# A change to a kernel

A Trainium2 kernel in raw Bass. Each change is traced through the code before it is run; then its result is given, and at the end why.

## The inputs

From the reference program:

~~~python
kernel_name = 'mk_macaron_d2_jaxref_r8_4ea749'
~~~

The reference program's inputs, by name, type and shape:

~~~text
L0_attn_x: float32 [8, 256, 128]
L0_attn_time_decay: float32 [128]
L0_attn_time_first: float32 [128]
L0_attn_W_tm: float32 [128, 384]
L0_attn_g1: float32 [128]
L0_attn_b1: float32 [128]
L0_attn_tmk: float32 [1, 1, 128]
L0_attn_tmv: float32 [1, 1, 128]
L0_attn_tmr: float32 [1, 1, 128]
L0_attn_W_cm: float32 [128, 512]
L0_attn_W_cp: float32 [512, 128]
L0_attn_g2: float32 [128]
L0_attn_b2: float32 [128]
L0_attn_cmk: float32 [1, 1, 128]
L0_attn_cmr: float32 [1, 1, 128]
L0_ffn_w_router: float32 [128, 8]
L0_ffn_fc1_w: float32 [8, 128, 256]
L0_ffn_fc2_w: float32 [8, 128, 128]
L0_ffn_gate_w: float32 [128, 256]
L0_ffn_up_w: float32 [128, 256]
L0_ffn_down_w: float32 [256, 128]
L1_attn_W_in: float32 [256, 128]
L1_attn_W_dt: float32 [16, 128]
L1_attn_b_dt: float32 [16]
L1_attn_W_B: float32 [1024, 128]
L1_attn_W_C: float32 [1024, 128]
L1_attn_W_out: float32 [128, 128]
L1_attn_A_log: float32 [16]
L1_ffn_w12: float32 [8, 256, 128]
L1_ffn_w3: float32 [8, 128, 128]
L1_ffn_shared_w1: float32 [512, 128]
L1_ffn_shared_w2: float32 [512, 128]
L1_ffn_shared_w3: float32 [128, 512]
L1_ffn_router_w: float32 [8, 128]
L1_ffn_expert_bias: float32 [8]
~~~

## The kernel

This version passes the check below. Parts that the changes do not touch are left out, as marked.

~~~python
from contextlib import ExitStack
import concourse.bass as bass
from concourse import mybir
ALU = mybir.AluOpType
ACT = mybir.ActivationFunctionType
AX = mybir.AxisListType
F32 = mybir.dt.float32
F32R = mybir.dt.float32r
BF16 = mybir.dt.bfloat16
U32 = mybir.dt.uint32
P = 128
BATCH, SEQ = 8, 256
TOKENS = BATCH * SEQ
TILES = TOKENS // P
BT = 4
BLK = BT * P
NBLK = TILES // BT
# ... lines 18 to 22 left out
        self.sem = sem
        self.base = 0
    def at(self, value):
        least = value if isinstance(value, int) else value.min_val
        assert least + self.base > 0
        return value + self.base
# ... lines 29 to 44 left out
    def load(self, sp, some=slice(None)):
# ... lines 46 to 61 left out
def three_pass(pe, out, weights, moving, start, stop):
    pe.matmul(out, weights[0], moving[0], start=start, stop=False)
    pe.matmul(out, weights[0], moving[1], start=False, stop=False)
    return pe.matmul(out, weights[1], moving[0], start=False, stop=stop)
# ... lines 66 to 69 left out
def ffn_stream(nc, tag, counts, spare, sb, ps, x, xt, consts, kinds, gate_dram, norm, loads=(), splits=(), out_dram=None, entry=None, begun=0, tail=None, heads=None, opening=None):
# ... lines 71 to 96 left out
        S, U = kind(n).shared, kind(n).units
# ... lines 98 to 119 left out
    with ExitStack() as ctx:
# ... lines 121 to 146 left out
        ps_t, ps_l = entry["banks"] if entry else [ctx.enter_context(ps(f"{tag}_ps_{n}", [P, BLK], F32)) for n in "tl"]
# ... lines 148 to 154 left out
        def by_tile(bank):
            return bank[:].rearrange("p (t h) -> p t h", h=HEADS)
# ... lines 157 to 159 left out
        def _(pe):
# ... lines 161 to 163 left out
            def up(n, u):
# ... lines 165 to 171 left out
                three_pass(pe, ps_a[:, u % 2], [t[:, unit(n, u), 0] for t in w.up], xs, True, True).then_inc(c["a"].sem, 1)
                pe.wait_ge(c["p1"].sem, c["p1"].at(g - 1))
                three_pass(pe, ps_b[:, u % 2], [t[:, unit(n, u), 1] for t in w.up], xs, True, True).then_inc(c["b"].sem, 1)
# ... lines 175 to 183 left out
            def turn_x(n):
# ... lines 185 to 190 left out
                last.then_inc(c["xt"].sem, 1)
            def route(n):
# ... lines 193 to 195 left out
                three_pass(pe, ps_l[0:EXPERTS, :], [t[:] for t in kind(n).w.router], xs, True, True).then_inc(c["lg"].sem, 1)
# ... lines 197 to 286 left out
        def _(act):
# ... lines 288 to 300 left out
            def high_x(n):
                act.wait_ge(c["xt"].sem, c["xt"].at(n + 1))
                nc.scalar.copy(xhi[:, cols(n)], ps_t[:]).then_inc(c["xhi"].sem, 1)
            def take_logits(n):
                act.wait_ge(c["lg"].sem, c["lg"].at(n + 1))
                nc.scalar.copy(logits_t[:], ps_l[0:EXPERTS, :]).then_inc(c["lgs"].sem, 1)
# ... lines 307 to 386 left out
        def _(dve):
# ... lines 388 to 416 left out
            def normal(n):
                dve.wait_ge(c["moments"].sem, c["moments"].at(n + 1))
                dve.wait_ge(c["rstd"].sem, c["rstd"].at(n + 1))
                dve.wait_ge(c["xt"].sem, c["xt"].at(n))
# ... lines 421 to 429 left out
            def choose(n):
# ... lines 431 to 433 left out
                else:
# ... lines 435 to 438 left out
                    nc.vector.tensor_tensor(key[:], score[:], kind(n).bias[:].unsqueeze(1).broadcast_to([P, BT, EXPERTS]),
# ... lines 440 to 451 left out
                nc.vector.tensor_tensor(hot[:], rank[:].unsqueeze(1).broadcast_to([P, 2, BT, EXPERTS]),
                                        topi[:, :, 0:2].rearrange("p j k -> p k j").unsqueeze(3).broadcast_to(
                                            [P, 2, BT, EXPERTS]), ALU.is_equal).then_inc(c["hot"].sem, 1)
            def add_out(n):
                dve.wait_ge(c["ot"].sem, c["ot"].at(n + 1))
                xb = x[:, bass.ts(n % NBLK, BT)]
                nc.vector.scalar_tensor_tensor(out=xb, in0=ps_o[:].rearrange("p (j c) -> p j c", j=BT), scalar=0.5,
                                               in1=xb, op0=ALU.mult, op1=ALU.add).then_inc(c["out"].sem, 1)
            def body(n):
                U = kind(n).units
                for p in range(U):
# ... lines 463 to 477 left out
                        measure(n + 3)
                    if heads and n == BLOCKS - 1:
                        if p == 5:
                            measure(BLOCKS + 2)
                        if p == 8:
# ... lines 483 to 489 stand in the diff
                            low_x(BLOCKS + 2)
                            heads.step_sizes(dve, 0, 0, BT)
                            heads.split_sums(dve, 0, 0, BT)
                    if heads and (n, p) == (BLOCKS - 2, 9):
                        heads.masks(dve)
# ... lines 495 to 502 left out
            def next_stage(n, p):
                if (n, p) in NEXT_STATS:
                    next_stats(NEXT_STATS[n, p])
                if (n, p) == (TAIL - 1, 2):
                    prepare_vectors(nc, dve, c, entry["vec"])
                if (n, p) == (TAIL, 0):
                    prepare_diagonals(nc, dve, c, entry["vec"], consts, entry)
# ... lines 510 to 638 left out
        def _(sp):
            def rows(n, between=None):
                part = n % NBLK
                sp.wait_ge(c["gts"].sem, c["gts"].at(n + 1))
                sp.dma_start(gate_dram[bass.ts(part, EXPERTS * BT)], gates_t[:]).then_inc(c["stored"].sem, 16)
                sp.wait_ge(c["stored"].sem, c["stored"].at(n * 16 + 16))
                sp.sem_inc(c["store"].sem, 1)
                for e in range(EXPERTS):
# ... lines 647 to 652 left out
                    sp.dma_start(gate_row[:, e % ROWS], source.broadcast_to([P, BLK])).then_inc(c[f"row{e % ROWS}"].sem, 16)
            def store(n):
                if out_dram is None or n < BLOCKS - NBLK:
                    return
                some = bass.ts(n % NBLK, BT)
                sp.wait_ge(c["out"].sem, c["out"].at(n + 1))
                sp.dma_start(out_dram[:, some], x[:, some]).then_inc(c["io"].sem, 16)
            if opening:
                own, source, vectors = opening
                def take(k, some):
                    sp.dma_start(x[:, some], source[:, some]).then_inc(c[f"x{k}"].sem, 16)
# ... lines 664 to 702 left out
        last = nc.vector.bn_stats(entry["stats"][:, j], x[:, j])
# ... lines 704 to 706 left out
        last = nc.vector.bn_aggr(entry["mom"][:, j], entry["stats"][:, j])
    return last
def scale_norms(nc, pool, c, consts, entry, m):
    G = nc.gpsimd
    some = slice(BT * m, BT * (m + 1))
# ... lines 712 to 720 left out
    G.tensor_tensor(r[:, 5:7], r[:, 2:4], r[:, 4:5].broadcast_to([P, 2, BT]), ALU.mult).then_inc(c["r_rs"].sem, 1)
# ... lines 722 to 725 left out
        last = nc.scalar.activation(entry[dst][m][:, j], x[:, m * BT + j], ACT.Identity, bias=r[:, bias, j:j + 1],
                                    scale=r[:, scale, j:j + 1])
# ... lines 728 to 737 left out
    V = nc.vector
    dve.wait_ge(c["rw_raw"].sem, c["rw_raw"].at(v["landed"]))
    for dst, src in (("omk", "tmk"), ("omv", "tmv"), ("omr", "tmr"), ("omck", "cmk"), ("omcr", "cmr")):
        last = V.tensor_scalar(v[dst], v[src], -1.0, 1.0, ALU.mult, ALU.add)
# ... lines 742 to 748 left out
    V = nc.vector
# ... lines 750 to 753 left out
def rwkv_phase(nc, counts, spare, sb, ps, x, xt, consts, w, v, entry, norm):
# ... lines 755 to 759 left out
    with ExitStack() as ctx:
# ... lines 761 to 770 left out
        sums, aa = (tiles(n, [P, 1 + BLK]) for n in ("sums", "aa"))
# ... lines 772 to 792 left out
        def _(pe):
# ... lines 794 to 819 left out
                pe.wait_ge(c["r_g"].sem, c["r_g"].at(m + 1))
# ... lines 821 to 843 left out
            def turn_out(m):
                h = m % 2
                pe.wait_ge(c["r_gate"].sem, c["r_gate"].at(m + 1))
                for j in range(BT):
                    b, s = j // 2, j % 2
                    part = grown[2][:, bass.ts(j, P)]
# ... lines 850 to 852 left out
            def head_turn(m):
# ... lines 854 to 857 left out
                last.then_inc(c["xt"].sem, 1)
# ... lines 859 to 927 left out
        def _(act):
            A = nc.scalar.activation
# ... lines 930 to 942 left out
            def take_z(m):
# ... lines 944 to 947 left out
                A(zf[h][:], val_bank(m)[:], ACT.Identity, bias=v["b1"], scale=v["g1"]).then_inc(c["r_zf"].sem, 1)
            def decays(m):
                h = m % 2
                act.wait_ge(c["r_low"].sem, c["r_low"].at(m + 1))
                A(t1[h][:], t1[h][:], ACT.Exp)
                A(t2[h][:], t2[h][:], ACT.Exp, scale=-1.0).then_inc(c["r_d"].sem, 1)
            def logs(m):
                h = m % 2
                act.wait_ge(c["r_S"].sem, c["r_S"].at(m + 1))
                A(sums[h][:, 1:1 + BLK], sums[h][:, 1:1 + BLK], ACT.Ln).then_inc(c["r_ln"].sem, 1)
            def factors(m):
# ... lines 959 to 961 left out
                A(t2[h][:], t2[h][:], ACT.Exp, scale=-1.0).then_inc(c["r_e"].sem, 1)
            def thresh(m):
# ... lines 964 to 967 left out
                A(th[h][:], gam[h][:], ACT.Tanh, bias=v["nuwh"], scale=0.5).then_inc(c["r_th"].sem, 1)
            def receive(m):
# ... lines 970 to 973 left out
                A(gate_of(m), mixed[4][:], ACT.Tanh, scale=0.5).then_inc(c["r_tr"].sem, 1)
            def shifted_k(m):
# ... lines 976 to 979 left out
                A(seqs(xpk[h][:]), prev(x2[h]), ACT.Copy, scale=v["omck"]).then_inc(c["r_xk"].sem, 1)
            def shifted_r(m):
# ... lines 982 to 985 left out
                A(seqs(xpr[h][:]), prev(x2[h]), ACT.Copy, scale=v["omcr"]).then_inc(c["r_xr"].sem, 1)
# ... lines 987 to 995 left out
            def take_z2(m):
# ... lines 997 to 1001 left out
                A(zf2[h][:], val_bank(m)[:], ACT.Identity, bias=v["b2"], scale=v["g2"]).then_inc(c["r_zf2"].sem, 1)
            def receive2(m):
                h = m % 2
                act.wait_ge(c["r_rr"].sem, c["r_rr"].at(m + 1))
                A(xpr[h][:], xpr[h][:], ACT.Tanh, scale=0.5).then_inc(c["r_tr2"].sem, 1)
            def head_high(m):
                act.wait_ge(c["xt"].sem, c["xt"].at(m + 1))
                nc.scalar.copy(xt[0][:, bass.ts(m, BLK)], mixed[4][:]).then_inc(c["xhi"].sem, 1)
# ... lines 1010 to 1062 left out
        def _(dve):
# ... lines 1064 to 1081 left out
                                       op0=ALU.add, op1=ALU.subtract).then_inc(c["r_g"].sem, 1)
            def parts(m):
                h = m % 2
                dve.wait_ge(c["r_g"].sem, c["r_g"].at(m + 1))
                V.tensor_scalar(t1[h][:], gam[h][:], 0.0, None, ALU.min)
                V.tensor_scalar(t2[h][:], gam[h][:], 0.0, None, ALU.max).then_inc(c["r_low"].sem, 1)
            def total(m):
                h = m % 2
                dve.wait_ge(c["r_d"].sem, c["r_d"].at(m + 1))
                V.tensor_tensor_scan(sums[h][:, 1:1 + BLK], t1[h][:], t2[h][:], 0.0, ALU.mult, ALU.add).then_inc(c["r_S"].sem, 1)
            def lead2(m):
                h = m % 2
                dve.wait_ge(c["r_ln"].sem, c["r_ln"].at(m + 1))
                V.tensor_tensor(gam[h][:], gam[h][:], sums[h][:, 0:BLK], ALU.add).then_inc(c["r_g2"].sem, 1)
# ... lines 1096 to 1200 left out
            def head_low(m):
                dve.wait_ge(c["xhi"].sem, c["xhi"].at(m + 1))
                some = bass.ts(m, BLK)
                V.tensor_tensor(xt[1][:, some], mixed[4][:], xt[0][:, some].bitcast(F32), ALU.subtract).then_inc(c["xlo"].sem, 1)
# ... lines 1205 to 1355 left out
HEADS, STATE, HEAD_DIM = 16, 64, 8
MAMBA_SEMS = ("m_pu m_first m_th m_st m_mom m_c m_rs m_tok m_t m_xh m_xl m_pj m_u m_na m_ex m_ln m_dt m_dA m_dh m_dl m_zs m_sum m_ee "
              "m_bc m_bh m_mask m_grid m_cut m_rest m_wide m_C m_H m_T m_mv m_D m_cap m_E m_CB m_off m_read m_xp m_xd m_Y m_yc m_sel m_yo m_yb m_yt m_yT m_yh m_yl m_ow "
              "m_out m_sl").split()
SPENT = (RWKV_SEMS + [None] * len(MAMBA_SEMS))[:len(MAMBA_SEMS)]
class MambaHead:
    def __init__(self, sb, nc, counts, w_dt, vec, u, xt, ident):
        self.nc, self.c, self.w_dt, self.vec, self.u, self.xt, self.ident = nc, counts, w_dt, vec, u, xt, ident
        self.exp_a = sb("mb_expa", [P, HEADS], F32)
        self.na = sb("mb_na", [P, TILES, HEADS], F32)
        self.grid = sb("mb_grid", [P, TILES, HEADS], F32)
        self.cut = sb("mb_cut", [P, 2, TILES * HEADS], F32)
        self.cut_p = [sb("mb_cut" + p, [P, 2, TILES * HEADS], F32R) for p in ("hi", "lo")]
        self.gt_f, self.le_f, self.later = (sb("mb_" + n, [P, P], F32) for n in ("gt_f", "le_f", "later"))
        self.gt, self.le = (sb("mb_" + n, [P, P], F32R) for n in ("gt", "le"))
        self.odd, self.even, self.minus_odd, self.minus_low = (sb("mb_" + n, [P, 1], F32)
                                                               for n in ("odd", "even", "minus_odd", "minus_low"))
        self.own = sb("mb_own", [P, 4], F32)
    def steps(self, pe, a, b, bank):
# ... lines 1375 to 1388 stand in the diff
        if part == 0:
            A(self.exp_a[:], self.vec["a_log"][:], ACT.Exp)
        A(some, some, ACT.Exp).then_inc(c["m_ex"].sem, 1)
        act.wait_ge(c["m_ex"].sem, c["m_ex"].at(part + 1))
        A(some, some, ACT.Ln, bias=1.0).then_inc(c["m_ln"].sem, 1)
    def step_sizes(self, dve, part, a, b):
        c, V, u, na = self.c, self.nc.vector, self.u[:, a:b], self.na[:, a:b]
        dve.wait_ge(c["m_ln"].sem, c["m_ln"].at(part + 1))
        V.scalar_tensor_tensor(out=u, in0=u, scalar=0.0, in1=na, op0=ALU.max, op1=ALU.add).then_inc(c["m_dt"].sem, 1)
        dve.wait_ge(c["m_dt"].sem, c["m_dt"].at(part + 1))
        V.scalar_tensor_tensor(out=na, in0=u, scalar=-1.0, in1=self.exp_a[:].unsqueeze(1).broadcast_to([P, b - a, HEADS]),
                               op0=ALU.mult, op1=ALU.mult).then_inc(c["m_dA"].sem, 1)
    def split_sums(self, dve, part, a, b):
        c, V = self.c, self.nc.vector
        FLOOR, GRID = -128.0, 24576.0
        flat = self.na[:, a:b].rearrange("p t h -> p (t h)")
        grid = self.grid[:, a:b].rearrange("p t h -> p (t h)")
        cut, cut_hi, cut_lo = (t[:, :, a * HEADS:b * HEADS] for t in (self.cut, *self.cut_p))
        dve.wait_ge(c["m_dA"].sem, c["m_dA"].at(part + 1))
        V.tensor_scalar(grid, flat, FLOOR, GRID, ALU.max, ALU.add).then_inc(c["m_grid"].sem, 1)
        dve.wait_ge(c["m_grid"].sem, c["m_grid"].at(4 * part + 1))
        V.tensor_scalar(cut[:, 0], grid, -GRID, None, ALU.add).then_inc(c["m_grid"].sem, 1)
        dve.wait_ge(c["m_grid"].sem, c["m_grid"].at(4 * part + 2))
        V.scalar_tensor_tensor(out=cut[:, 1], in0=flat, scalar=FLOOR, in1=cut[:, 0], op0=ALU.max,
                               op1=ALU.subtract).then_inc(c["m_grid"].sem, 1)
        dve.wait_ge(c["m_grid"].sem, c["m_grid"].at(4 * part + 3))
        V.tensor_copy(cut_hi, cut).then_inc(c["m_cut"].sem, 1)
        dve.wait_ge(c["m_cut"].sem, c["m_cut"].at(part + 1))
        V.tensor_tensor(cut_lo, cut, cut_hi.bitcast(F32), ALU.subtract).then_inc(c["m_rest"].sem, 1)
# ... lines 1418 to 1427 left out
        c, V, LATER = self.c, self.nc.vector, -32768.0
# ... lines 1429 to 1432 left out
    def row_masks(self, dve):
        c, V = self.c, self.nc.vector
# ... lines 1435 to 1440 left out
        V.tensor_reduce(self.own[:], self.ident[:].rearrange("p (g k) -> p k g", k=4), AX.X, ALU.add).then_inc(c["m_mask"].sem, 1)
class MambaTail:
    def __init__(self, sb, nc, counts, x, zs, w_out, ident):
        self.nc, self.c, self.x, self.zs, self.w_out, self.ident = nc, counts, x, zs, w_out, ident
        self.ee = sb("mb_ee", [P, 2, BATCH, HEADS], F32)
# ... lines 1446 to 1458 left out
        for part in range(3):
# ... lines 1460 to 1477 left out
    def gated(self, dve, m, seq, bank):
        c, V, yo, ytok, zs = self.c, self.nc.vector, self.yo, self.ytok, self.zs
        dve.wait_ge(c["m_sel"].sem, c["m_sel"].at(m + 1))
        V.tensor_tensor(self.by_head(yo[:]), self.turned(bank[:, 2]), self.spread(self.ee[:, 1, seq]), ALU.mult).then_inc(c["m_yo"].sem, 1)
# ... lines 1482 to 1491 left out
    def add_out(self, dve, m, seq, bank):
        c = self.c
        dve.wait_ge(c["m_ow"].sem, c["m_ow"].at(m + 1))
        xb = self.x[:, bass.ts(seq, 2)]
        self.nc.vector.tensor_tensor(xb, bank[:, 2:4], xb, ALU.add).then_inc(c["m_out"].sem, 1)
def mamba_phase(nc, counts, spare, sb, ps, x, xt, consts, w, keep, spent, norm, head, tail):
# ... lines 1498 to 1501 left out
    GROUPS = HEADS // 4
    PIECES = (0, 2, 1, 3)
    with ExitStack() as ctx:
# ... lines 1505 to 1511 left out
        dt, dA = u, head.na
        dAp = [one("dA" + p, [P, TILES, HEADS], F32R) for p in ("hi", "lo")]
        ee = tail.ee
        xp, xd = tiles("xp", [P, 2, HEADS, 32]), tiles("xd", [P, HEADS, 32])
        bc = tiles("bc", [P, 4, 4, SEQ])
# ... lines 1517 to 1520 left out
        odd, even, minus_odd, minus_low, own, later = head.odd, head.even, head.minus_odd, head.minus_low, head.own, head.later
        cut, cut_p = head.cut, head.cut_p
        wide = [one("wide" + p, [P, TILES, P], F32R) for p in ("hi", "lo")]
        off = tiles("off", [P, 4, P])
        first = [off[0][:].rearrange("p k l -> p (k l)").bitcast(F32R)] + [cut_p[1][:].rearrange("p k l -> p (k l)")] * 3
        parts = tiles("parts", [P, BLK], F32R)
        ends, starts = wide
        sm = [tiles(f"sm{q}", [P, 4, P]) for q in range(2)]
        ps_d = [ctx.enter_context(ps(f"mb_d{t}", [P, 4, P], F32)) for t in range(2)]
# ... lines 1530 to 1541 stand in the diff
            return not isinstance(m, int) or m > 0
        def head_of(q, k):
            return 4 * q + 2 * (k % 2) + k // 2
        def columns(t, r):
            return t[:, 4 * r:4 * r + 4, HEAD_DIM * r:HEAD_DIM * r + HEAD_DIM]
        def spread_rows(t, kind):
            return t[:].rearrange("p t (q r k) -> p (t q) r k", q=GROUPS, r=8)[:, :, 4 * kind:4 * kind + 4]
        def compact(t, kind):
            return t[:, kind].rearrange("p (g k) -> p g k", k=4).unsqueeze(2).broadcast_to([P, TILES * GROUPS, 4, 4])
        SOON, LATE = slice(0, BT * GROUPS), slice(BT * GROUPS, TILES * GROUPS)
        def half(q, j, more=True):
            return ps_c[((3 if more else 2) * q + j) % 2]
        @block.tensor
        def _(pe):
            def piece(h, m, k, bank):
                for j in range(4):
                    last = three_pass(pe, bank[:, j], [t[:, PIECES[k], bass.ts(j, P)] for t in w["bc"]],
                                      [q[:, bass.ts(m, SEQ)] for q in xt], True, True)
# ... lines 1560 to 1581 left out
            def products(h, m, q, t, more):
                bank_free(m, q, t, more)
                for k in (0, 2, 1, 3):
# ... lines 1585 to 1587 left out
                    last = pe.matmul(half(q, t, more)[:, k, 0:SEQ - t * P], bc[h][state, r, j, bass.ts(t, P)],
                                     bc[h][state, 2 + r, j, t * P:SEQ], start=True, stop=True)
                last.then_inc(c["m_CB"].sem, 1)
            def cumulate(g, bank):
# ... lines 1592 to 1594 left out
                last.then_inc(c["m_C"].sem, 1)
            def outputs(h, m, q):
# ... lines 1597 to 1601 left out
                for part in range(3):
                    for k in range(4):
# ... lines 1604 to 1607 left out
                        last = pe.matmul(ps_yt[quarter, part], lhs, rhs, start=q == 0 and part == 0,
                                         stop=q == GROUPS - 1 and part == 2)
                last.then_inc(c["m_Y"].sem, 1)
            def turn_head(b, bank):
# ... lines 1612 to 1614 left out
                last.then_inc(c["xt"].sem, 1)
            def section(h, m, first=False, more=True, head=None, group=None):
                for q in range(GROUPS):
                    decay(h, m, q)
                    products(h, m, q, 0, more)
                    if q == 3 and not more:
                        tail.turn_y(pe, m - 1, ps_y)
                    if q == 1 and not first:
                        pe.wait_ge(c["m_T"].sem, c["m_T"].at(min(m + 2, 4) if isinstance(m, int) else 4))
                        if head is not None:
                            pe.wait_ge(c["xlo"].sem, c["xlo"].at(head + 1))
                        tail.to_tokens(pe, m - 1, ps_y)
# ... lines 1627 to 1631 left out
                    if q == 0 and head is not None:
                        pe.wait_ge(c["m_out"].sem, c["m_out"].at(m - 1))
                        turn_head(head, ps_y)
                    if first and q == 1:
                        pe.wait_ge(c["m_ee"].sem, c["m_ee"].at(2))
                        sums(1, 2, BATCH)
                    if group and q == (3 if first else 0):
                        if first:
                            pe.wait_ge(c["m_ee"].sem, c["m_ee"].at(3))
                            pe.wait_ge(c["m_wide"].sem, c["m_wide"].at(2))
                        else:
                            pe.wait_ge(c["m_T"].sem, c["m_T"].at(group))
                            pe.wait_ge(c["m_out"].sem, c["m_out"].at(m - 1))
                        cumulate(group, sums_of[group])
                    if q == 3 and not first and more:
                        tail.turn_y(pe, m - 1, ps_y)
# ... lines 1648 to 1650 left out
                if not first:
                    tail.project_out(pe, m - 1, ps_y)
            def turn():
                pe.wait_ge(c["m_tok"].sem, c["m_tok"].at(1))
                for t in range(BT):
                    last = pe.transpose(ps_y[:, t], xn[:, t], ident[:])
                last.then_inc(c["m_t"].sem, 1)
            def sums(part, a, b):
                pe.wait_ge(c["m_dl"].sem, c["m_dl"].at(part + 1))
# ... lines 1660 to 1677 stand in the diff
            for name, k in credit.items():
                pe.sem_inc(c[name].sem, k)
            project(0)
            project(1)
            pe.wait_ge(c["m_first"].sem, c["m_first"].at(1))
            cumulate(0, sums_of[0])
# ... lines 1684 to 1694 stand in the diff
            section(0, 0, first=True, group=1)
            section(1, 1, group=2)
            section(0, 2, group=3)
            with pe.Fori(0, 2) as i:
                section(1, i * 2 + 3)
                section(0, i * 2 + 4, head=i)
# ... lines 1701 to 1703 left out
        def _(act):
            A = nc.scalar.activation
            def take_bc(h, m, k, bank):
                act.wait_ge(c["m_bc"].sem, c["m_bc"].at(m * 4 + (k + 1)))
                nc.scalar.copy(bc[h][:, PIECES[k]], bank[:]).then_inc(c["m_bh"].sem, 1)
            def take_yt(h, m):
                act.wait_ge(c["m_Y"].sem, c["m_Y"].at(m * 4 + 4))
                nc.scalar.copy(yt[:], ps_yt[:, 0:3]).then_inc(c["m_yc"].sem, 1)
            def bend(m):
                act.wait_ge(c["m_sl"].sem, c["m_sl"].at(m))
                A(bent, zs[:, bass.ds(m * 2, 2)], ACT.Tanh).then_inc(c["m_th"].sem, 1)
            def high_head(b, bank):
                act.wait_ge(c["xt"].sem, c["xt"].at(b + 1))
                nc.scalar.copy(xt[0][:, bass.ts(b, BLK)], bank[:].rearrange("p j c -> p (j c)")).then_inc(c["xhi"].sem, 1)
            def section(h, m, first=False, more=True, head=None, group=None):
                for q in range(GROUPS):
                    for t in range(2):
                        g = m * 8 + (2 * q + t)
                        act.wait_ge(c["m_cap"].sem, c["m_cap"].at(g + 1))
                        A(sm[q % 2][t][:], sm[q % 2][t][:], ACT.Exp).then_inc(c["m_E"].sem, 1)
                        if t == 0:
                            act.wait_ge(c["m_CB"].sem, c["m_CB"].at(g + 1))
                            nc.scalar.copy(off[q % 2][:], half(q, 0, more)[:, :, P:SEQ]).then_inc(c["m_off"].sem, 1)
                            if q == 3 and not more:
                                tail.take_y(act, m - 1, ps_y)
# ... lines 1729 to 1736 left out
                    if q == 0 and head is not None:
                        high_head(head, ps_y)
                    if q == 1 and not first:
                        bend(m - 1)
                    if q == 3 and not first and more:
                        tail.take_y(act, m - 1, ps_y)
                    if more:
                        take_bc(1 - h, m + 1, q, half(q, 2))
            def take_x():
                act.wait_ge(c["m_t"].sem, c["m_t"].at(1))
                nc.scalar.copy(xt[0][:, bass.ts(3, BLK)], ps_y[:].rearrange("p j c -> p (j c)")).then_inc(c["m_xh"].sem, 1)
            def take_in(k):
                act.wait_ge(c["m_pj"].sem, c["m_pj"].at(k + 1))
                tiles2 = slice(2 * k, 2 * k + 2)
                nc.scalar.copy(xraw[:, tiles2], ps_in[k % 2][:, :, 0:P])
                A(zs[:, tiles2], ps_in[k % 2][:, :, P:2 * P], ACT.Copy, scale=0.5).then_inc(c["m_zs"].sem, 1)
            def take_sums(g):
                act.wait_ge(c["m_C"].sem, c["m_C"].at(g + 1))
                if g == 1:
                    act.wait_ge(c["m_wide"].sem, c["m_wide"].at(2))
                elif g:
                    act.wait_ge(c["m_T"].sem, c["m_T"].at(g))
# ... lines 1759 to 1765 stand in the diff
                if kind:
                    last.then_inc(c["m_wide"].sem, 1)
            take_in(0)
            take_in(1)
            take_sums(0)
            take_x()
# ... lines 1772 to 1785 stand in the diff
            section(0, 2, group=3)
            with act.Fori(0, 2) as i:
                section(1, i * 2 + 3)
                section(0, i * 2 + 4, head=i)
            section(1, BATCH - 1, more=False)
# ... lines 1791 to 1793 left out
        def _(dve):
            V = nc.vector
            def widen_first():
# ... lines 1797 to 1800 left out
                last.then_inc(c["m_first"].sem, 1)
            def split_decays(part, a, b):
                V.tensor_copy(dAp[0][:, a:b], dA[:, a:b]).then_inc(c["m_dh"].sem, 1)
                dve.wait_ge(c["m_dh"].sem, c["m_dh"].at(part + 1))
                V.tensor_tensor(dAp[1][:, a:b], dA[:, a:b], dAp[0][:, a:b].bitcast(F32), ALU.subtract).then_inc(c["m_dl"].sem, 1)
            def widen_late():
                for kind in range(2):
                    last = V.tensor_copy(spread_rows(wide[1], kind)[:, LATE], compact(cut_p[1], kind)[:, LATE])
                last.then_inc(c["m_wide"].sem, 1)
            def row_parts(g, bank):
                dve.wait_ge(c["m_H"].sem, c["m_H"].at(g + 1))
                V.scalar_tensor_tensor(out=parts[g % 2][:], in0=first[g].bitcast(F32), scalar=minus_low[:],
                                       in1=bank[:].rearrange("p t l -> p (t l)"), op0=ALU.mult,
                                       op1=ALU.add).then_inc(c["m_T"].sem, 1)
                dve.wait_ge(c["m_T"].sem, c["m_T"].at(g + 1))
                some = slice(g * BT, g * BT + BT)
                of = parts[g % 2][:].bitcast(F32).rearrange("p (t l) -> p t l", t=BT)
                V.tensor_scalar(ends[:, some], of, even[:], odd[:], ALU.mult, ALU.add)
                V.tensor_scalar(starts[:, some], of, minus_odd[:], even[:], ALU.mult, ALU.add).then_inc(c["m_grid"].sem, 1)
# ... lines 1820 to 1826 left out
            def capped(m, q, t, first):
# ... lines 1828 to 1831 left out
                V.scalar_tensor_tensor(out=sm[q % 2][t][:], in0=ps_d[t][:], scalar=0.0,
                                       in1=later[:].unsqueeze(1).broadcast_to([P, 4, P]), op0=ALU.min,
                                       op1=ALU.add).then_inc(c["m_cap"].sem, 1)
            def silu(m):
                dve.wait_ge(c["m_th"].sem, c["m_th"].at(m + 1))
                some = zs[:, bass.ds(m * 2, 2)]
# ... lines 1838 to 1855 left out
            def low_head(b, bank):
                dve.wait_ge(c["xhi"].sem, c["xhi"].at(b + 1))
                some = bass.ts(b, BLK)
                V.tensor_tensor(xt[1][:, some], bank[:].rearrange("p j c -> p (j c)"), xt[0][:, some].bitcast(F32),
                                ALU.subtract).then_inc(c["xlo"].sem, 1)
            def section(h, m, first=False, more=True, measured=None, head=None, group=None):
                for q in range(GROUPS):
# ... lines 1863 to 1868 left out
                    for t in range(2):
                        decayed(m, q, t, more)
                        if (q, t) == (3, 0) and not more:
                            tail.low_y(dve, m - 1, ps_y)
# ... lines 1873 to 1878 left out
                    if q == 0 and head is not None:
                        low_head(head, ps_y)
                    if q == 2 and not first:
                        silu(m - 1)
                        dve.wait_ge(c["m_sl"].sem, c["m_sl"].at(m))
                        tail.gated(dve, m - 1, m - 1, ps_y)
                    if q == 3 and not first and more:
                        tail.low_y(dve, m - 1, ps_y)
                    if q == 3 and measured is not None:
                        normal_head(measured)
                if not first:
                    tail.add_out(dve, m - 1, m - 1, ps_y)
# ... lines 1891 to 1903 left out
            def low_x():
                dve.wait_ge(c["m_xh"].sem, c["m_xh"].at(1))
                some = bass.ts(3, BLK)
                V.tensor_tensor(xt[1][:, some], ps_y[:].rearrange("p j c -> p (j c)"), xt[0][:, some].bitcast(F32),
                                ALU.subtract).then_inc(c["m_xl"].sem, 1)
            measured_last()
            widen_first()
            normed()
# ... lines 1912 to 1918 stand in the diff
            section(0, 0, first=True, group=1)
            section(1, 1, group=2)
            section(0, 2, group=3)
            with dve.Fori(0, 2) as i:
                section(1, i * 2 + 3, measured=i)
                section(0, i * 2 + 4, head=i)
# ... lines 1925 to 1927 left out
        def _(pool):
            G = nc.gpsimd
            def inputs(h, m, used):
                if used:
                    pool.wait_ge(c["m_Y"].sem, c["m_Y"].at(m * 4 - 4))
                for t in range(2):
                    xin = xraw[:, m * 2 + t].rearrange("p (h d) -> p h d", d=HEAD_DIM)
                    for r in range(GROUPS):
                        s = slice(4 * r, 4 * r + 4)
                        last = G.tensor_tensor(columns(xp[h][:, t], r), xin[:, s],
                                               dt[:, m * 2 + t, s].unsqueeze(2).broadcast_to([P, 4, HEAD_DIM]), ALU.mult)
                last.then_inc(c["m_xp"].sem, 1)
                pool.wait_ge(c["m_xp"].sem, c["m_xp"].at(m + 1))
                for r in range(GROUPS):
                    last = G.tensor_tensor(columns(xd[h], r), columns(xp[h][:, 0], r),
                                           ee[:, 0, m, 4 * r:4 * r + 4].unsqueeze(2).broadcast_to([P, 4, HEAD_DIM]), ALU.mult)
                last.then_inc(c["m_xd"].sem, 1)
            def ranges(h, m):
                if m_positive(m) and not (isinstance(m, int) and m < 2):
                    pool.wait_ge(c["m_D"].sem, c["m_D"].at(m * 8 - 8))
                col = own[:].rearrange("p (b a) -> p a b", a=2).unsqueeze(3).broadcast_to([P, 2, 2, P])
                for t in range(2):
                    G.tensor_tensor(mv[t][h][:].rearrange("p (a b) l -> p a b l", a=2),
                                    ends[:, m * 2 + t].bitcast(F32).unsqueeze(1).unsqueeze(1).broadcast_to([P, 2, 2, P]),
                                    col, ALU.mult)
                G.tensor_copy(rows[h][:], starts[:, bass.ds(m * 2, 2)]).then_inc(c["m_mv"].sem, 1)
# ... lines 1954 to 1957 left out
            def section(h, m, first=False, more=True, measured=None):
                for q in range(GROUPS):
# ... lines 1960 to 1965 left out
                    if q == 2 and first:
                        pool.wait_ge(c["m_ee"].sem, c["m_ee"].at(2))
# ... lines 1968 to 1979 left out
            pool.wait_ge(c["m_grid"].sem, c["m_grid"].at(4))
            ranges(0, 0)
            pool.wait_ge(c["m_ee"].sem, c["m_ee"].at(1))
            inputs(0, 0, False)
            section(0, 0, first=True)
            pool.wait_ge(c["m_grid"].sem, c["m_grid"].at(8))
            pool.wait_ge(c["m_ee"].sem, c["m_ee"].at(3))
            section(1, 1)
            section(0, 2)
            pool.wait_ge(c["m_grid"].sem, c["m_grid"].at(10))
            with pool.Fori(0, 2) as i:
# ... lines 1991 to 1999 stand in the diff
                    "m_xp": 1, "m_xd": 1, "m_Y": 4, "m_yc": 1, "m_sel": 1, "m_yo": 1, "m_yb": 1, "m_yt": 1, "m_yT": 1,
                    "m_yh": 1, "m_yl": 1, "m_ow": 1, "m_out": 1, "m_th": 1, "m_sl": 1}.items():
        c[name].base += k * BATCH
def program(nc, a, out):
    with ExitStack() as ctx:
        def sb(name, shape, dt):
            return ctx.enter_context(nc.sbuf_tensor(name, shape, dt))
        def sem(name):
            return ctx.enter_context(nc.semaphore(name))
        x = sb("x", [P, TILES, P], F32)
        xt = [sb(f"xt_{s}", [P, TOKENS], F32R) for s in ("hi", "lo")]
        consts = {
            "ident": sb("ident", [P, P], F32),
            "iota8": sb("iota8", [P, BT, EXPERTS], F32),
            "minus_half": sb("minus_half", [P, TILES], F32),
# ... lines 2015 to 2019 left out
        names = ("a b sil p1 hhi hlo prod row0 row1 row2 row3 store stored down route xn xt xhi xlo lg lgs lgt gth gates gt gts acc_s ot out "
# ... lines 2021 to 2044 left out
        def owned(scope):
            return lambda name, shape, dt: scope.enter_context(nc.sbuf_tensor(name, shape, dt))
# ... lines 2047 to 2052 left out
        kept = {"xraw": sb("mb_xraw", [P, TILES, P], F32)}
        mb_vec = {"b_dt": sb("mb_bdt", [P, HEADS], F32), "a_log": sb("mb_alog", [P, HEADS], F32)}
        stage_a = kept["xraw"][:].rearrange("p t c -> p (t c)")
        stage_b = sb("mb_stage", [P, 3 * P + HEADS], F32)
        mb_raws = [stage_b[:, 0:2 * P], stage_b[:, 3 * P:3 * P + HEADS], stage_b[:, 2 * P:3 * P],
                   stage_a[:, 0:8 * P], stage_a[:, 8 * P:16 * P]]
        row = [P, HEADS]
        mb_sources = [a["L1_attn_W_in"], a["L1_attn_W_dt"], a["L1_attn_W_out"], a["L1_attn_W_B"], a["L1_attn_W_C"]]
        mb = RawWeights(None, counts, "mb", [(None, [(whole, source)], None, None) for source in mb_sources], [
            (mb_vec["b_dt"][:], a["L1_attn_b_dt"].rearrange("(q e) -> q e", q=1).broadcast_to(row)),
            (mb_vec["a_log"][:], a["L1_attn_A_log"].rearrange("(q e) -> q e", q=1).broadcast_to(row))], raws=mb_raws)
        layer0 = ctx.enter_context(ExitStack())
        w0 = FfnWeights(owned(layer0), "w0", 2)
        w0_jobs = ffn_jobs(
            w0, a["L0_ffn_gate_w"].rearrange("d (s i) -> d s i", i=P), a["L0_ffn_up_w"].rearrange("d (s i) -> d s i", i=P),
# ... lines 2068 to 2075 stand in the diff
        rwkv_scope = layer0.enter_context(ExitStack())
        rw = {n: owned(rwkv_scope)(f"rw_{n}", [P, k, P], F32) for n, k in (("tm", 3), ("cm", 4), ("cp", 4), ("tmrow", 3))}
        names = {"w": "time_decay", "u": "time_first", "g1": "g1", "b1": "b1", "g2": "g2", "b2": "b2", "tmk": "tmk",
                 "tmv": "tmv", "tmr": "tmr", "cmk": "cmk", "cmr": "cmr"}
        vec = owned(rwkv_scope)("rw_vec", [P, len(names) + 6], F32)
        v = {n: vec[:, k:k + 1] for k, n in enumerate(list(names) + ["omk", "omv", "omr", "omck", "omcr", "nuwh"])}
# ... lines 2082 to 2086 left out
        entry = {n: owned(rwkv_scope)("rw_" + n, shape, F32) for n, shape in (
            ("stats", [P, TILES, 6]), ("mom", [P, TILES, 2]), ("rs", [P, NBLK, 7, BT]), ("diag", [P, 3, P]), ("half_ident", [P, P]))}
        for n in ("ytok", "ztok"):
            entry[n] = [owned(rwkv_scope)(f"rw_{n}{h}", [P, BT, P], F32) for h in range(NBLK)]
        entry.update(vec=v, weights=rw, y0=owned(rwkv_scope)("rw_y00", [P, BT * P // SEQ, SEQ + 1], F32),
# ... lines 2092 to 2094 left out
        for q, n in enumerate(("tmk", "tmv", "tmr")):
            vectors.append((rw["tmrow"][:, q], a["L0_attn_" + n].rearrange("q r p -> q (r p)").broadcast_to([P, P])))
        vectors.append((bias[:], a["L1_ffn_expert_bias"].rearrange("(a e) -> a e", a=1).broadcast_to([P, EXPERTS])))
# ... lines 2098 to 2104 left out
        S = w0.shared
# ... lines 2106 to 2109 left out
        def mamba_head():
            kept["u"] = stage_b[:, 0:TILES * HEADS].rearrange("p (t h) -> p t h", h=HEADS)
            return MambaHead(owned(ctx), nc, counts, mb_w["dt"], mb_vec, kept["u"], xt, consts["ident"])
        def mamba_stage(head):
            keep = owned(ctx)
            kept.update(zs=keep("mb_zs", [P, TILES, P], F32))
            tail = MambaTail(keep, nc, counts, x, kept["zs"], mb_w["out"], consts["ident"])
            mamba_phase(nc, counts, spare, scoped, ps, x, xt, consts, mb_w, kept, w0.down, norm, head, tail)
# ... lines 2118 to 2123 left out
        for k, stage in enumerate(STAGES):
# ... lines 2125 to 2128 left out
            if stage[:3] == "ffn" and (k == 0 or STAGES[k - 1][:3] != "ffn"):
# ... lines 2130 to 2133 left out
                head = mamba_head() if later == "mamba" else None
# ... lines 2135 to 2175 left out
~~~

## The check

Each version is built for the chip and then run in the instruction-level simulator with its race detector on. The run must end, and the outputs must be finite and agree with the reference within bounds. A version can fail by a data race, a semaphore race, a deadlock, NaN or inf, wrong values, a read of memory that it has not written, or a refusal by the build. The simulator fills memory that was never written with NaN and refuses most reads of bytes that still belong to an earlier tile. The race detector takes semaphore waits and drains, with what follows from them, as order. Queue order serves between TensorE's matmuls and transposes, except in the row-tile case below; on another engine it does not order a compute instruction's write after an earlier compute instruction's read, whatever the distance. It also counts as data races, when nothing orders them, two engines on one PSUM bank and 32-partition quadrant, reads included; two matmuls from different row tiles of one tiling mode into one bank and quadrant; and two Pool instructions in which different Q7 cores both read or both write the same 16 partitions, the cores being counted from each operand's start partition. A wait on an engine's compute instruction covers its earlier compute instructions. Most reads of SBUF or PSUM bytes last written under another tensor's name are refused, padding included.

## Change 1, to the kernel above

~~~diff
--- before.py
+++ after.py
@@ -483,7 +483,10 @@
                             normal(BLOCKS + 2)
                         if p == 3:
                             dve.wait_ge(c["raw_lo"].sem, c["raw_lo"].at(len(splits)))
-                            heads.biased(dve, 0, 0, BT, by_tile(ps_l))
+                            dve.wait_ge(c["m_pu"].sem, c["m_pu"].at(1))
+                            heads.biased(0, BT, by_tile(ps_l)[:, 0:BT]).then_inc(c["m_u"].sem, 1)
+                            dve.wait_ge(c["m_u"].sem, c["m_u"].at(1))
+                            heads.minus_size(0, BT).then_inc(c["m_na"].sem, 1)
                         if p == 7:
                             heads.row_masks(dve)
                         if p == 10:
@@ -1375,14 +1378,13 @@
         for t in range(a, b):
             last = three_pass(pe, bank[:, t], [q[:, bass.ts(t, P)] for q in self.xt], self.w_dt, True, True)
         last.then_inc(self.c["m_pu"].sem, 1)
-    def biased(self, dve, part, a, b, bank):
-        c, V, some = self.c, self.nc.vector, self.u[:, a:b]
-        dve.wait_ge(c["m_pu"].sem, c["m_pu"].at(part + 1))
-        V.tensor_tensor(some, bank[:, a:b], self.vec["b_dt"][:].unsqueeze(1).broadcast_to([P, b - a, HEADS]),
-                        ALU.add).then_inc(c["m_u"].sem, 1)
-        dve.wait_ge(c["m_u"].sem, c["m_u"].at(part + 1))
-        V.scalar_tensor_tensor(out=self.na[:, a:b], in0=some, scalar=-1.0, in1=some, op0=ALU.mult,
-                               op1=ALU.min).then_inc(c["m_na"].sem, 1)
+    def biased(self, a, b, steps):
+        return self.nc.vector.tensor_tensor(self.u[:, a:b], steps, self.vec["b_dt"][:].unsqueeze(1).broadcast_to(
+            [P, b - a, HEADS]), ALU.add)
+    def minus_size(self, a, b):
+        some = self.u[:, a:b]
+        return self.nc.vector.scalar_tensor_tensor(out=self.na[:, a:b], in0=some, scalar=-1.0, in1=some, op0=ALU.mult,
+                                                   op1=ALU.min)
     def softplus(self, act, part, a, b):
         c, A, some = self.c, self.nc.scalar.activation, self.na[:, a:b]
         act.wait_ge(c["m_na"].sem, c["m_na"].at(part + 1))
@@ -1530,12 +1532,11 @@
         ps_c = [ctx.enter_context(ps(f"mb_c{t}", [P, 4, SEQ], F32)) for t in range(2)]
         ps_yt = ctx.enter_context(ps("mb_pyt", [P, 4, P], F32))
         ps_y = ctx.enter_context(ps("mb_y", [P, 4, P], F32))
-        ps_u = ps_yt[:, 0:2].rearrange("p t (m h) -> p (t m) h", h=HEADS)
         sums_of = (ps_d[0], ps_y, ps_y, ps_y)
         ps_in = [ps_c[k].rearrange("p (t f) s -> p t (f s)", t=2) for k in range(2)]
         xn = sm[0][0]
         bent = cut[:, 0].rearrange("p (t c) -> p t c", t=2)
-        ps_sum = ps_y[:, 0:2].rearrange("p t (m h) -> p t m h", h=HEADS)
+        ps_sum = [t[:, 0:2].rearrange("p t (m h) -> p t m h", h=HEADS) for t in (ps_yt, ps_y)]
         block = ctx.enter_context(nc.Block())
         ident = consts["ident"]
         def m_positive(m):
@@ -1660,18 +1661,22 @@
                 for t, tri in ((0, head.gt), (1, head.le)):
                     for k in range(2):
                         some = dAp[k][:].rearrange("p (m t) h -> p t m h", t=2)[:, t, a:b]
-                        last = pe.matmul(ps_sum[:, t, a:b], tri[:], some, start=k == 0, stop=k == 1)
+                        last = pe.matmul(ps_sum[part][:, t, a:b], tri[:], some, start=k == 0, stop=k == 1)
                 last.then_inc(c["m_sum"].sem, 1)
             def project(k):
                 if k >= 2:
                     pe.wait_ge(c["m_zs"].sem, c["m_zs"].at(k - 1))
+                if k >= 4:
+                    pe.wait_ge(c["m_u"].sem, c["m_u"].at(k - 2))
+                name, columns = ("in_dt", 2 * P + HEADS) if k >= 2 else ("in", 2 * P)
                 for t in range(2):
-                    last = three_pass(pe, ps_in[k % 2][:, t, 0:2 * P], [q[:, bass.ts(2 * k + t, P)] for q in xt],
-                                      w["in"], True, True)
+                    last = three_pass(pe, ps_in[k % 2][:, t, 0:columns], [q[:, bass.ts(2 * k + t, P)] for q in xt],
+                                      w[name], True, True)
                 last.then_inc(c["m_pj"].sem, 1)
             def begin_piece(k):
                 if k < 2:
                     pe.wait_ge(c["m_zs"].sem, c["m_zs"].at(7 + k))
+                    pe.wait_ge(c["m_u"].sem, c["m_u"].at(6 + k))
                 else:
                     pe.wait_ge(c["m_bh"].sem, c["m_bh"].at(k - 1))
                 piece(0, 0, k, ps_c[k % 2])
@@ -1684,11 +1689,12 @@
             turn()
             project(2)
             project(3)
+            sums(0, 0, 2)
+            project(4)
+            project(5)
             pe.wait_ge(c["m_xl"].sem, c["m_xl"].at(1))
-            head.steps(pe, BT, TILES, ps_u)
-            sums(0, 0, 2)
-            for k in range(4, 8):
-                project(k)
+            project(6)
+            project(7)
             for k in range(4):
                 begin_piece(k)
             pe.wait_ge(c["m_T"].sem, c["m_T"].at(1))
@@ -1759,7 +1765,7 @@
                 nc.scalar.copy(first[g], sums_of[g][:].rearrange("p t l -> p (t l)")).then_inc(c["m_H"].sem, 1)
             def take_ends(part, a, b):
                 act.wait_ge(c["m_sum"].sem, c["m_sum"].at(part + 1))
-                A(ee[:, :, a:b], ps_sum[:, :, a:b], ACT.Exp).then_inc(c["m_ee"].sem, 1)
+                A(ee[:, :, a:b], ps_sum[part][:, :, a:b], ACT.Exp).then_inc(c["m_ee"].sem, 1)
             def widen_high(kind):
                 act.wait_ge(c["m_cut"].sem, c["m_cut"].at(2))
                 last = nc.scalar.copy(spread_rows(wide[0], kind)[:, LATE], compact(cut_p[0], kind)[:, LATE])
@@ -1772,14 +1778,14 @@
             take_in(2)
             take_in(3)
             take_ends(0, 0, 1)
-            take_in(4)
-            take_in(5)
+            for k in range(4, 8):
+                take_in(k)
+            take_bc(0, 0, 0, ps_c[0])
             head.softplus(act, 1, BT, TILES)
-            take_in(6)
-            take_in(7)
+            take_bc(0, 0, 1, ps_c[1])
             take_ends(0, 1, 2)
-            for k in range(4):
-                take_bc(0, 0, k, ps_c[k % 2])
+            take_bc(0, 0, 2, ps_c[0])
+            take_bc(0, 0, 3, ps_c[1])
             section(0, 0, first=True, group=1)
             act.wait_ge(c["m_rest"].sem, c["m_rest"].at(2))
             section(1, 1, group=2)
@@ -1912,7 +1918,11 @@
             split_decays(0, 0, BT)
             row_parts(0, sums_of[0])
             low_x()
-            head.biased(dve, 1, BT, TILES, ps_u)
+            for k in range(2, 8):
+                dve.wait_ge(c["m_zs"].sem, c["m_zs"].at(k + 1))
+                head.biased(2 * k, 2 * k + 2, ps_in[k % 2][:, :, 2 * P:2 * P + HEADS]).then_inc(c["m_u"].sem, 1)
+            dve.wait_ge(c["m_u"].sem, c["m_u"].at(7))
+            head.minus_size(BT, TILES).then_inc(c["m_na"].sem, 1)
             head.step_sizes(dve, 1, BT, TILES)
             head.split_sums(dve, 1, BT, TILES)
             split_decays(1, BT, TILES)
@@ -1991,9 +2001,9 @@
                 section(1, i * 2 + 3, measured=i)
                 section(0, i * 2 + 4)
             section(1, BATCH - 1, more=False)
-    for name, k in {"m_mask": 1, "m_grid": 10, "m_cut": 2, "m_rest": 2, "m_wide": 2, "m_pu": 2, "m_first": 1, "m_C": 4, "m_H": 4, "m_T": 4,
+    for name, k in {"m_mask": 1, "m_grid": 10, "m_cut": 2, "m_rest": 2, "m_wide": 2, "m_pu": 1, "m_first": 1, "m_C": 4, "m_H": 4, "m_T": 4,
                     "m_st": 1, "m_mom": 1, "m_c": 1, "m_rs": 1, "m_tok": 1, "m_t": 1, "m_xh": 1, "m_xl": 1, "m_pj": 8, "m_zs": 8,
-                    "m_u": 2, "m_na": 2, "m_ex": 2, "m_ln": 2, "m_dt": 2, "m_dA": 2, "m_dh": 2, "m_dl": 2, "m_sum": 2, "m_ee": 3,
+                    "m_u": 7, "m_na": 2, "m_ex": 2, "m_ln": 2, "m_dt": 2, "m_dA": 2, "m_dh": 2, "m_dl": 2, "m_sum": 2, "m_ee": 3,
                     "filled": 3}.items():
         c[name].base += k
     for name, k in {"m_bc": 4, "m_bh": 4, "m_mv": 1, "m_D": 8, "m_E": 8, "m_cap": 8, "m_CB": 8, "m_off": 4, "m_read": 8,
@@ -2068,8 +2078,9 @@
             a["L0_ffn_down_w"].rearrange("(s i) c -> i s c", i=P), a["L0_ffn_fc1_w"].rearrange("e d r -> d e r"),
             a["L0_ffn_fc2_w"].rearrange("e i c -> i e c"), a["L0_ffn_w_router"])
         flat = [t[:].rearrange("p s a c -> p (s a c)") for t in w0.up]
-        mb_w = {n: [t[:, a:b] for t in flat] for n, a, b in (("bc", 0, 16 * P), ("in", 16 * P, 18 * P), ("out", 18 * P, 19 * P),
-                                                             ("dt", 19 * P, 19 * P + HEADS))}
+        mb_w = {n: [t[:, a:b] for t in flat] for n, a, b in (("bc", 0, 16 * P), ("in", 16 * P, 18 * P), ("dt", 18 * P, 18 * P + HEADS),
+                                                             ("in_dt", 16 * P, 18 * P + HEADS),
+                                                             ("out", 18 * P + HEADS, 19 * P + HEADS))}
         places = [mb_w["in"], mb_w["dt"], mb_w["out"]] + [[t[:, 8 * k * P:8 * (k + 1) * P] for t in mb_w["bc"]] for k in range(2)]
         mb.jobs = [(None, parts, *place) for (_, parts, _, _), place in zip(mb.jobs, places)]
         mb_w["bc"] = [t.rearrange("p (r c) -> p r c", r=4) for t in mb_w["bc"]]
~~~

### Trace

1. The diff, hunk by hunk.
- H1: the stream's `biased` call is inlined for part 0 (`m_pu`, `m_u`, `m_na`, `ps_l`, `u`, `na`).
- H2: `biased` loses its waits and splits into `biased` and `minus_size`.
- H3: `ps_u` goes; `ps_sum` becomes a pair, `ps_yt` for part 0 and `ps_y` for part 1.
- H4: `sums` writes `ps_sum[part]`; `project(k>=2)` writes 272 columns with `w["in_dt"]`; new `m_u` waits in `project` and `begin_piece`.
- H5: PE order; `head.steps(pe, BT, TILES, ps_u)` goes; `project(4)`, `project(5)` move above the `m_xl` wait.
- H6: `take_ends` reads `ps_sum[part]`.
- H7: ACT order of `take_in`, `take_bc`, `softplus`, `take_ends`.
- H8: DVE runs six `biased` reads from `ps_in`, then `minus_size`.
- H9: bases `m_pu` 1, `m_u` 7.
- H10: weight columns of `dt`, `in_dt`, `out`.

2. H1/H2. The waits `m_pu` at 1 and `m_u` at 1 equal the old part-0 waits, and `by_tile(ps_l)[:, 0:BT]` equals the old `bank[:, a:b]`. `m_u` is 1 on entry to the phase.

3. H10. `in` is columns 2048..2304, `dt` 2304..2320, `in_dt` 2048..2320, `out` 2320..2448. The top, 19·128+16, is unchanged. `places` hands the jobs the new slices of the same tensors `w0.up`, so `in_dt` is written in full under that name by the `in` and `dt` jobs. The DVE line `dve.wait_ge(c["raw_lo"]...len(splits))` sits in the stream, before the phase. The job lines are left out.

4. H4 shapes. `ps_c[k]` is [128, 4, 256] fp32, two banks. `ps_in` regroups it to [128, 2, 512], one bank per `t`. Does 272 fit? The Trainium skill, "PSUM — Partial Sum Buffer", limits a matmul output to one bank of 512 fp32, and 272 is below that. The stationary operand is `xt` token columns, so output partitions are tokens, as in `steps`. Columns 256..272 hold the same dt projection. Each three-pass group opens with `start=True` in its own bank. DVE reads one PSUM input, [128, 2, 16] fp32, legal.

5. `m_u` by hand. DVE's read for k follows `m_zs` at k+1 and leaves `m_u` = k (k=2 gives 2, k=7 gives 7).
- `project(4)` overwrites `ps_in[0]`, last read for k=2: it waits `m_u` 2 and `m_zs` 3.
- `project(5)`: `m_u` 3, `m_zs` 4. `project(7)`: `m_u` 5, `m_zs` 6.
- `begin_piece(0)` writes `ps_c[0]`: `m_zs` 7, `m_u` 6. `begin_piece(1)`: `m_zs` 8, `m_u` 7.
- `project(2)`, `project(3)` follow banks DVE never read; `m_zs` 1 and 2 cover ACT.
One engine increments `m_u`; the total 7 matches H9. `m_pu` now has one increment, matching 1.

6. Can ACT and DVE meet on one `ps_in` bank? DVE's read k follows `take_in(k)` by `m_zs` k+1, whose increment sits on the second ACT read and covers the first. The next ACT read of that bank, `take_in(k+2)`, waits `m_pj` k+3, behind `project(k+2)`, behind `m_u` k. `take_bc(0,0,0)` waits `m_bc` 1, behind `m_u` 6; `take_bc(0,0,1)` is behind `m_u` 7. The chain holds for all six reads.

7. `xt` block 3. `project(4)`, `project(5)` read tiles 8..11, block 2, not touched by `take_x` or `low_x`. Tiles 12..15 are read by `project(6)`, `project(7)`, after `m_xl` 1. The old code also read tiles 4..7 before that wait. Which line publishes block 2 lies in the earlier phase and is left out; H1's neighbourhood shows `low_x(BLOCKS + 2)` inside the stream.

8. `ps_yt` for part 0. `sums(0,0,2)` writes `ps_yt[:, 0:2]`, columns m=0,1, after `m_dl` 1. It is the first access to that bank in the printed order. The group for t=0 finishes before t=1's `start` clears the bits; data stays. `take_ends(0,0,1)` and `take_ends(0,1,2)` read it after `m_sum` 1, giving `m_ee` 1 and 2. Does the next PE write collide? `outputs(0,0,0)` writes `ps_yt`; its waits and its place in `section` are in lines left out. What is printed: `take_ends(0,1,2)` stands on ACT before `take_bc(0,0,2)` and `take_bc(0,0,3)`, and `products` writes `half(q, t)`, the `ps_c` banks that those copies read, which needs those copies' `m_bh`. A wait on a later ACT instruction covers the earlier read. ACT's section, with its `m_E` increments, also comes later. Any output matmul depends on both. Stale written-bits: `start=q == 0 and part == 0` per quarter clears the bank's bits on the quadrant written.

9. `ps_y`. Moving `sums(0)` above the `m_xl` wait would collide with `low_x` on `ps_y`; it now writes `ps_yt`. `sums(1,2,BATCH)` writes `ps_y` in section 0, after the `m_xl` wait and `m_ee` 2; `low_x` follows `take_x` through `m_xh`. Its reader raises `m_ee` to 3, which `cumulate(1)` waits for. `ps_sum[1]` columns 2..8 are all written by `sums(1)`.

10. Removed `head.steps` part 1. It took one `m_pu` increment and whatever waits line 1375 region holds; the diff context shows only the loop and the increment. The DVE wait on `m_pu` 2 goes with it, replaced by `m_zs`.

11. Deadlock, start-up.
- PE: project 0,1; `cumulate(0)`; `turn`; project 2,3; `sums(0)` needs `m_dl` 1, from `split_decays(0)`, before `row_parts(0)` on DVE.
- DVE: `row_parts(0)` needs `m_H` 1 (`take_sums(0)`), `low_x` needs `take_x`; both come on ACT before `take_in(2)`.
- `project(4)` needs DVE k=2, needing `take_in(2)`: available. ACT `take_ends(0,0,1)` needs `sums(0)`, issued before `project(4)`.
- `project(6)` needs `m_u` 4, from `take_in(4)`; no cycle through k=7.
- ACT `take_bc(0)` needs piece 0: `m_zs` 7, `m_u` 6. `softplus(1)` needs `m_na` 2: DVE needs only `m_zs` 8, already given. `take_bc(1)` needs `m_u` 7. Pieces 2, 3 need `m_bh` 1, 2.
Every wait is met by an earlier instruction of its own or another queue. Increment order of `m_ee`, `m_bh`, `m_zs` is unchanged.

12. SBUF hazards. `biased` writes disjoint tiles `u[:, 4:6]` to `u[:, 14:16]`. `minus_size` reads `u[:, 4:16]` after `m_u` 7. `u` aliases `stage_b`, whose raw reads end at `raw_lo`, waited on DVE in H1. Pool reads `dt` tiles 0, 1 early, disjoint from these writes. `na[:, 4:16]` is written at the same queue position as before, apart from `split_decays(0)`'s tiles 0..4. `take_ends(0,1,2)` still feeds Pool through `m_ee` 2, a value with the same meaning.

13. Weighing. No fault follows from the printed lines: counts agree with the bases, banks are handed over by waits, values are the same product. The riskiest new access is DVE's read of `ps_in[k % 2][:, :, 256:272]` between ACT's read and PE's rewrite, closed by `dve.wait_ge(c["m_zs"]..., k + 1)` and `pe.wait_ge(c["m_u"]..., k - 2)`. Next is ACT's late read of `ps_yt`, ordered through later ACT increments, partly in unseen lines. The version is expected to pass; a data race is the likeliest alternative.

Verdict before the run: it passes the check (chance of passing: 85 in 100).

### Result

The version passed the check.

## Why change 1 passed

A near version failed with a data race:

~~~text
PsumBankConflict: PSUM bank conflict (core 0): Activation READ(mb_c0) and the earlier DVE READ(mb_c0) both use PSUM bank 2, partitions 0-31, and nothing orders them: the earlier instruction is DVE instruction #838 and engine Activation is only synchronized with DVE instructions through #831.
Prior Instruction I-7904 : DVE TensorTensor wait:S[r_g]>=7 out=[dt.float32@mb_stage_set+64:[[400, 128], [1, 32]]] in=[dt.float32@mb_c0_set+256:[[1024, 128], [512, 2], [1, 16]], dt.float32@mb_bdt_set:[[16, 128], [0, 2], [1, 16]]] op=AluOpType.add  update:S[r_low]++1
[cut]
~~~

From that version to this one:

~~~diff
--- before.py
+++ after.py
@@ -1920,5 +1920,5 @@
             low_x()
             for k in range(2, 8):
-                dve.wait_ge(c["m_pj"].sem, c["m_pj"].at(k + 1))
+                dve.wait_ge(c["m_zs"].sem, c["m_zs"].at(k + 1))
                 head.biased(2 * k, 2 * k + 2, ps_in[k % 2][:, :, 2 * P:2 * P + HEADS]).then_inc(c["m_u"].sem, 1)
             dve.wait_ge(c["m_u"].sem, c["m_u"].at(7))
~~~

The change adds a second reader to the `ps_in` banks. ACT's `take_in(k)` reads columns 0..256, and DVE's `head.biased` now reads columns 256..272. The Trainium skill, "PSUM — Partial Sum Buffer", states that two engines on one bank and quadrant collide, reads against reads and disjoint columns included. The check counts the same case as a race.

The near version used `dve.wait_ge(c["m_pj"].sem, c["m_pj"].at(k + 1))`. `take_in` waits on that same count, so both engines were released by PE together and nothing ordered them. The message shows this: DVE I-7904 reads `mb_c0_set+256` with pattern `[512, 2], [1, 16]` and writes `mb_stage_set+64`. That is `u` at element 64 = 4·16, tile 4, so k=2. The ACT read is likely `take_in(2)`; the message as printed does not give that instruction. Message and skill page agree.

The passing version waits on `m_zs` at k+1, which is incremented by the second read in `take_in(k)` and covers the first. The way back is closed by `pe.wait_ge(c["m_u"].sem, c["m_u"].at(k - 2))` in `project` and `at(6 + k)` in `begin_piece`. These put PE's rewrite, and ACT's next read, behind DVE. On the chip: not run.

The trace in hindsight. Step 6 decided it, with step 5's counts: the `m_zs` wait at k+1 is the line whose absence raised the conflict.

Step 10 says the diff context "shows only the loop and the increment" of `steps`. The diff continues directly from `def steps`, so the function is printed whole and holds no wait; that doubt was needless.

Steps 3 (job lines), 7 (who publishes `xt` block 2) and 8 (the waits of `outputs`) rested on left-out lines. The simulator pass settles all three for the check.

To carry over. When a change adds a second engine reading a PSUM bank and quadrant, even at disjoint columns, check that one reader waits, directly or through other engines' waits, on the other's read, and not only on the producer's semaphore. Check also that the next matmul into that bank and quadrant is ordered after the new reader's read, directly or through other engines' waits.
